# A change to a kernel

A Trainium2 kernel in raw Bass for eight cores. Each change is traced through the code before it is run; then its result is given, and at the end why.

## The inputs

The reference program's inputs, by name, type and shape, before any split over the cores:

~~~text
L0_attn_x: float32 [4, 512, 512]
L0_attn_Wqk_w: float32 [128, 512]
L0_attn_Wqk_b: float32 [128]
L0_attn_Wv_w: float32 [64, 512]
L0_attn_Wv_b: float32 [64]
L0_attn_Wo_w: float32 [512, 64]
L0_attn_Wo_b: float32 [512]
L0_ffn_base_W: float32 [512, 512]
L0_ffn_base_b: float32 [512]
L0_ffn_router_W: float32 [15, 512]
L0_ffn_router_b: float32 [15]
L0_ffn_A: float32 [8, 16, 512]
L0_ffn_B: float32 [8, 512, 16]
L0_ffn_expert_map: int32 [15]
L0_c: float32 [4, 512]
L0_wmod: float32 [512, 3072]
L1_attn_wq: float32 [512, 512]
L1_attn_wk: float32 [512, 128]
L1_attn_wv: float32 [512, 128]
L1_attn_wo: float32 [512, 512]
L1_ffn_W: float32 [512, 512]
L1_ffn_b: float32 [512]
L1_ffn_Wq: float32 [256, 512]
L1_ffn_Wk: float32 [256, 512]
L1_ffn_A: float32 [8, 16, 512]
L1_ffn_Bm: float32 [8, 512, 16]
L1_c: float32 [4, 512]
L1_wmod: float32 [512, 3072]
~~~

## The kernel

This version passes the check below. Parts that the changes do not touch are left out, as marked.

~~~python
import concourse.bass as bass
from concourse import mybir
from contextlib import ExitStack
F32 = mybir.dt.float32
F32R = mybir.dt.float32r
BF16 = mybir.dt.bfloat16
I32 = mybir.dt.int32
ALU = mybir.AluOpType
ACT = mybir.ActivationFunctionType
AX = mybir.AxisListType
CORES = 8
P = 128
D = 512
N = 512
TT = N // P
CH = D // P
OWN = P // 2
NQ = TT * OWN
UT = NQ // P
EPS = 1e-5
GATE_MIN = 0.25
NEG = -1e30
BIG = 3e38
NMAP = 15
E, R, DK = 8, 16, 32
LORA_SCALE0 = 2.0
RING = 2
H0, HD0 = 8, 8
KV, REP, HD1 = 8, 4, 16
STEPS = 4
BLK = 32
STACK = 3 * BLK
JW = 4
MAX_AT, MAX_STEP = STACK, 48
HALF = P // 2
HEADS1 = HALF // HD1
PAD = HALF - HD0
KW = [NQ - OWN * kt for kt in range(TT)]
KOFF = [REP * sum(KW[:kt]) for kt in range(TT)]
PRW = REP * sum(KW)
KM1 = [(0, 0, 1), (1, 0, 1), (0, 1, 1), (1, 1, 1), (2, 0, 2), (3, 0, 2)]
QM1 = [(k, pr, ts) for pr in range(2) for k in range(2) for ts in ((3,), (2,), (0, 1))]
UNITS0 = H0 * TT
LAG = 2
LATE = 2
BETWEEN0 = [(3, "mx", 1), (6, "mx", 2), (7, "gate", 0, 0), (11, "gate", 0, 1), (14, "mx", 3), (15, "mod", 0, 3),
            (19, "mod", 0, 4), (22, "mx", 4), (23, "mod", 1, 0)]
UNITS1 = KV * len(KM1)
BETWEEN1 = [(0, "q", 2), (1, "mx", 0, 1), (1, "q", 3), (4, "sk", 1, 2), (5, "sq", 2, 0), (6, "sq", 2, 1),
            (8, "mx", 1, 0), (9, "sk", 1, 3), (10, "mx", 1, 1), (11, "sq", 3, 0), (12, "sq", 3, 1), (20, "mx", 2, 0), (22, "mx", 2, 1), (32, "mx", 3, 0), (34, "mx", 3, 1)]
MOD_ORDER = [0, 1, 2, 5, 3, 4]
def job_table():
    table, jobs, reads_done = {}, {}, {}
    def add(job, bank, reads=1):
        n, r = jobs.get(bank, 0), reads_done.get(bank, 0)
        table[job] = (bank, n, r, r + reads)
        jobs[bank], reads_done[bank] = n + 1, r + reads
    add("mod0.0", "A"), add("mod0.1", "T")
    for c, bank in enumerate(("X0", "X1", "X2", "K0")):
# ... lines 60 to 62 left out
    for n in range(STEPS * 2 * TT):
        add(f"x0.{n}", f"X{n % 3}")
        add(f"e0.{n}", f"K{n % 2}")
    add("mx0.0", "T")
    for _, what, *which in BETWEEN0:
        add(f"mx0.{which[0]}" if what == "mx" else f"{what}{which[0]}.{which[1]}", "T")
    add("pv0.0", "A", 2), add("pv0.1", "K2", 2)
    add("mod1.1", "T"), add("gate1.0", "T")
    for q, bank in enumerate(("X1", "X2", "K0", "K1")):
        add(f"y0.{q}", bank)
    for c, bank in enumerate(("A", "K2", "X0", "X1")):
        add(f"t1.{c}", bank)
    add("ar0.0", "X2", 2), add("ar0.1", "K0", 2)
    for q, bank in enumerate(("K1", "K2", "A", "X0")):
# ... lines 77 to 79 left out
    for c, bank in enumerate(("X2", "K0", "X1", "K1")):
# ... lines 81 to 102 left out
def ahead0(unit):
    return min(UNITS0, 6 + 2 * (unit + 1), 13 + unit)
def ahead1(unit):
    return min(STEPS * len(QM1), 10 + 4 * (unit + 1), 12 + unit + unit // 2)
JOBS = job_table()
GATES = (2, 5)
MOD_JOBS = [f"gate{layer}.{GATES.index(kind)}" if kind in GATES else f"mod{layer}.{kind}"
            for layer in range(2) for kind in MOD_ORDER]
BANKS = ["X0", "X1", "X2", "K0", "K1", "K2", "T", "A"]
def build(nc, t):
    with ExitStack() as ctx:
        def sb(name, shape, dt=F32):
            return ctx.enter_context(nc.sbuf_tensor(name, shape, dt))
        def sem(name):
            return ctx.enter_context(nc.semaphore(name))
        x = sb("x", [P, TT, D])
        xq = sb("xq", [P, UT, D])
# ... lines 120 to 122 left out
        QS = sb("QS", [P, STEPS, REP // 2, TT, 2 * OWN], F32R)
        KS = sb("KS", [P, KV, N], F32R)
        PR = sb("PR", [P, 2, PRW])
        vals = sb("vals", [P, PAD + TT * KV * P])
        strips = vals[:, PAD:].rearrange("p (t h w) -> p t h w", t=TT, h=KV)
        oT0 = sb("oT0", [H0 * HD0 + 1, N])
        oT1 = sb("oT1", [P, REP, NQ])
        sums = sb("sums", [HALF, N])
# ... lines 131 to 141 left out
        wo1 = sb("wo1", [P, CH, D])
# ... lines 143 to 150 left out
        consts = sb("consts", [P, 9])
        head_rows0, head_rows1, max_rows, bqk = consts[:, 0:4], consts[:, 4:6], consts[:, 6:8], consts[:, 8:9]
        maskq = sb("maskq", [P, N])
        maskk_f = sb("maskk_f", [P, P])
        maskk = sb("maskk", [P, P], BF16)
        ident = sb("ident", [P, P])
        identb = sb("identb", [P, P], BF16)
        pick = sb("pick", [P, P // BLK, 7 * BLK], F32R)
        ones = sb("ones", [P, P])
        fours = sb("fours", [P, P])
        epscol = sb("epscol", [P, 1])
        half = sb("half", [P, 1])
        c_in = sb("c_in", [P, 2 * CH])
# ... lines 164 to 185 left out
        def max_column(buffer, odd, k, j):
            return max_parts[buffer][:, j:j + 1, 0, k, 1 + odd].bitcast(F32)
# ... lines 188 to 194 left out
        qp_lo = hTL[:, 0:2, :].rearrange("p c (g n) -> p (c g) n", g=2)
        qk_hi, qk_lo = hTR, hTL
        QSf = QS[:, :, :, :, :].rearrange("p g r (u t) n -> p (g r u) (t n)", u=2)
        h3R, h3L = QSf[:, 0:CH, :], QSf[:, CH:2 * CH, :]
        wQK, wA1 = wq1, wk1
        junk = [w[:, :, :].rearrange("p c n -> p (c n)") for w in (wqk0, war)]
        hw = oT1[:, 0:2, :].rearrange("p a (t n) -> p (a t) n", t=2)
        hwT = oT1[:, 2:4, :].rearrange("p a (t n) -> p (a t) n", t=2)
        ps = {k: ctx.enter_context(nc.psum_tensor(k, [P, 512], F32)) for k in BANKS}
        full = {k: sem(f"full_{k}") for k in BANKS}
        read = {k: sem(f"read_{k}") for k in BANKS}
        ld = {k: sem(f"ld_{k}") for k in ("c", "x0", "x1", "x2", "x3", "consts", "qkv0", "wo0", "ffn0", "wbase",
                                          "kvq1", "wo1", "w1", "wqk1", "a1", "b1", "bias1", "xq", "out")}
        ld_mod = [sem(f"ld_mod{n}") for n in range(RING)]
        ld_first = [[sem(f"ld_first{n}_{c}") for c in range(CH)] for n in range(RING)]
        s_mstep, s_msum = sem("mod_step"), sem("mod_summed")
        s_init = sem("init")
        s_const = sem("const")
        s_rows = sem("max_rows_set")
# ... lines 214 to 222 left out
        s_pv = sem("values_done")
# ... lines 224 to 226 left out
        def bank(job):
            return ps[JOBS[job][0]]
        def free(eng, job):
            b, _, r, _ = JOBS[job]
            if r:
                eng.wait_ge(read[b], r)
        def filled(eng, job):
            b, n, _, _ = JOBS[job]
            eng.wait_ge(full[b], n + 1)
        def drained(eng, job, short=0):
            b, _, _, r = JOBS[job]
            eng.wait_ge(read[b], r - short)
        def fill(job):
            return full[JOBS[job][0]]
        def drain(job):
            return read[JOBS[job][0]]
        LN_TILES = [TT, TT, TT, UT]
        LN_AT = [sum(LN_TILES[:p]) for p in range(4)]
        XN_TILES = [n - (p > 0) for p, n in enumerate(LN_TILES)]
        BY_PE = {1: (0, 2)}
        XN_AT = [sum(XN_TILES[:p]) for p in range(5)]
        HT_AT = {1: 0, 3: CH}
        def column_parts(u):
            return [slice(0, D // 2), slice(D // 2, D)] if u == UT - 1 else [slice(0, D)]
        block = ctx.enter_context(nc.Block())
        @block.sync
        def _(sp):
            def chunks(w):
                return w.rearrange("(c p) n -> p c n", p=P)
            def row_to_all(dst, v, s):
                sp.dma_start(dst, v.rearrange("(a n) -> a n", a=1).to_broadcast([P, v.shape[0]])).then_inc(s, 16)
            def load_mod(layer, i):
                n = 6 * layer + i
                kind = MOD_ORDER[i]
                if n < RING:
                    for c in range(CH):
                        sp.dma_start(wmod[:, n, c, :], t["wmod0"][c * P:(c + 1) * P, kind * D:(kind + 1) * D])\
                            .then_inc(ld_first[n][c], 16)
                    return
                sp.wait_ge(s_msum, n - RING + 1)
                sp.dma_start(wmod[:, n % RING, :, :], chunks(t[f"wmod{layer}"])[:, :, kind * D:(kind + 1) * D])\
                    .then_inc(ld_mod[n % RING], 16)
# ... lines 269 to 273 left out
            load_mod(0, 1)
            sp.dma_start(wqk0[:, :, :], chunks(t["wqk0"])).then_inc(ld["qkv0"], 16)
            sp.dma_start(wv0[:, :, :], chunks(t["wv0"])).then_inc(ld["qkv0"], 16)
            row_to_all(bv[:, :], t["bv0"], ld["qkv0"])
            load_mod(0, 2)
            sp.dma_start(wo0[:, :], t["wo0"]).then_inc(ld["wo0"], 16)
            load_mod(0, 3)
            sp.dma_start(wbase[:, :, :], chunks(t["wbase"])).then_inc(ld["wbase"], 16)
            load_mod(0, 4)
            load_mod(0, 5)
            sp.dma_start(war[:, :, :], chunks(t["war"])).then_inc(ld["ffn0"], 16)
            sp.dma_start(wB[:, :], t["wB0"]).then_inc(ld["ffn0"], 16)
            row_to_all(bias[:, :], t["bbase"], ld["ffn0"])
            row_to_all(brout[:, :], t["brout"], ld["ffn0"])
            row_to_all(emap[:, :], t["emap"], ld["ffn0"])
            sp.wait_ge(s_init, 1)
            sp.dma_start(maskq[:, N - P:N], t["maskq"]).then_inc(ld["consts"], 16)
            sp.dma_start(maskk_f[:, :], t["maskk"]).then_inc(ld["consts"], 16)
            for i in range(3):
                load_mod(1, i)
            sp.dma_start(wk1[:, :, :], chunks(t["wk1"])).then_inc(ld["kvq1"], 16)
            sp.dma_start(wq1[:, :, :], chunks(t["wq1"])).then_inc(ld["kvq1"], 16)
            sp.dma_start(wv1[:, :, :], chunks(t["wv1"])).then_inc(ld["kvq1"], 16)
            sp.dma_start(wo1[:, :, :], chunks(t["wo1"])).then_inc(ld["wo1"], 16)
            for i in range(3, 6):
                load_mod(1, i)
            sp.wait_ge(s_wlo, CH)
            sp.dma_start(wbase[:, :, :], chunks(t["wW1"])).then_inc(ld["w1"], 16)
            sp.wait_ge(s_bg, 1)
            row_to_all(bias[:, :], t["b1"], ld["bias1"])
            filled(sp, "y1.3")
            sp.dma_start(wB[:, :], t["wB1"]).then_inc(ld["b1"], 16)
            for q in range(TT):
                drained(sp, f"y1.{q}")
            for odd in range(2):
                sp.dma_start(xq[odd * OWN:(odd + 1) * OWN, :, :], x[0:OWN, odd::2, :]).then_inc(ld["xq"], 16)
            filled(sp, "q1.1")
            sp.dma_start(wQK[:, :, :], chunks(t["wQK1"])).then_inc(ld["wqk1"], 16)
            filled(sp, "k1")
            sp.dma_start(wA1[:, :, :], chunks(t["wA1"])).then_inc(ld["a1"], 16)
            for u in range(UT):
                parts = column_parts(u)
                for i, part in enumerate(parts):
                    drained(sp, f"y3.{u}", len(parts) - 1 - i)
                    sp.dma_start(t["out"][u * P:(u + 1) * P, part], xq[:, u, part]).then_inc(ld["out"], 16)
            sp.wait_ge(ld["out"], 16 * (UT + 1))
        @block.gpsimd
        def _(gp):
            gp.memset(maskq[:, :], 0.0).then_inc(s_init, 1)
            gp.memset(ident[:, :], 0.0).then_inc(s_init, 1)
            gp.memset(epscol[:, :], EPS).then_inc(s_init, 1)
            gp.memset(half[:, :], -0.5).then_inc(s_init, 1)
            gp.wait_ge(s_init, 4)
            gp.affine_select(out=ident[:, :], in_=ident[:, :], compare_op=ALU.not_equal, fill=1.0, base=0,
                             pattern=[[-1, P]], channel_multiplier=1).then_inc(s_init, 1)
            gp.memset(ones[:, :], 1.0).then_inc(s_init, 1)
            gp.memset(pick[:, :, :].bitcast(F32), 0.0).then_inc(s_init, 1)
            gp.memset(mpad[:, :, :].bitcast(F32), 0.0).then_inc(s_init, 1)
            gp.memset(vals[:, :], 0.0).then_inc(s_init, 1)
            gp.wait_ge(s_init, 9)
            gp.memset(strips[:, :, :, HALF:HALF + HD0], float(H0 * HD0) ** 0.5).then_inc(s_init, 1)
            def deviation(p, q):
                n = LN_AT[p] + q
                gp.wait_ge(s_stats, n + 1)
                gp.tensor_tensor(vareps[:, q:q + 1], mv[:, q, 1:2], epscol[:, :], ALU.add).then_inc(s_var, 1)
                gp.wait_ge(s_var, n + 1)
                gp.tensor_tensor(rstd[:, q:q + 1], vareps[:, q:q + 1], half[:, :], ALU.pow).then_inc(s_rstd, 1)
                if q == XN_TILES[p]:
                    return
                gp.wait_ge(s_rstd, n + 1)
                gp.tensor_scalar(shifts[:, q:q + 1], mv[:, q, 0:1], rstd[:, q:q + 1], -1.0, ALU.mult, ALU.mult).then_inc(s_shift, 1)
            def bounded_gate(layer, which):
                job, n = f"gate{layer}.{which}", 2 * layer + which
                g = gate[:, which, :]
                drained(gp, job)
                gp.tensor_scalar(gsign[:, :], g, 0.0, 0.5, ALU.is_ge, ALU.subtract).then_inc(s_gstep, 1)
                gp.wait_ge(s_gstep, 3 * n + 1)
                gp.tensor_tensor(g, g, gsign[:, :], ALU.mult).then_inc(s_gstep, 1)
                gp.wait_ge(s_gstep, 3 * n + 2)
                gp.tensor_scalar(g, g, 2 * GATE_MIN, None, ALU.max).then_inc(s_gstep, 1)
                gp.wait_ge(s_gstep, 3 * n + 3)
                gp.tensor_tensor(g, g, gsign[:, :], ALU.mult).then_inc(s_gate, 1)
                gp.wait_ge(s_gate, n + 1)
            def gated(w, which, s):
                gp.tensor_tensor(w, w, gate[0:w.shape[0], which, :], ALU.mult).then_inc(s, 1)
            def gated_bias():
                gp.tensor_tensor(gbias[:, :], bias[:, :], gate[:, 1, :], ALU.mult).then_inc(s_bg, 1)
            def split(w, hi, lo, made, s_hi, s_lo):
                for c in range(CH):
                    gp.tensor_copy(hi[:, c, :], w[:, c, :]).then_inc(s_hi, 1)
                for c in range(CH):
                    gp.wait_ge(s_hi, made + c + 1)
                    gp.tensor_tensor(lo[:, c, :], w[:, c, :], hi[:, c, :].bitcast(F32), ALU.subtract).then_inc(s_lo, 1)
            gp.wait_ge(s_init, 10)
            for q in range(TT):
                deviation(0, q)
# ... lines 370 to 377 left out
            gp.wait_ge(s_wg, CH)
            split(wbase, w_hi, w_lo, 0, s_whi, s_wlo)
            gated(wB[:, :], 1, s_wg)
            gated_bias()
            for q in range(TT):
                deviation(1, q)
            gp.memset(strips[:, :, :, HALF:HALF + HD1], 1.0).then_inc(s_init, 1)
            def low_parts(p, lo, hi, src):
                for c in range(CH):
                    gp.wait_ge(s_hhi, HT_AT[p] + c + 1)
                    gp.tensor_tensor(lo[:, c, :], src[:, c, :], hi[:, c, :].bitcast(F32), ALU.subtract).then_inc(s_hlo, 1)
            low_parts(1, hTL, hTR, hT)
            gp.wait_ge(s_bg, 1)
# ... lines 391 to 397 left out
            bounded_gate(1, 1)
            gp.wait_ge(ld["wo1"], 16)
            for c in range(CH):
                gated(wo1[:, c, :], 0, s_wog)
            gp.wait_ge(ld["w1"], 16)
            for c in range(CH):
                gated(wbase[:, c, :], 1, s_wg)
            gp.wait_ge(s_wg, 2 * CH + 1)
            drained(gp, "y1.3")
            split(wbase, w_hi, w_lo, CH, s_whi, s_wlo)
            gp.wait_ge(ld["b1"], 16)
            gated(wB[:, :], 1, s_wg)
            gp.wait_ge(ld["bias1"], 16)
            gated_bias()
            gp.wait_ge(ld["wqk1"], 16)
            filled(gp, f"sq1.{STEPS - 1}.1")
            split(wQK, qk_hi, qk_lo, 0, s_qkhi, s_qklo)
# ... lines 415 to 420 left out
            for u in range(UT):
                gp.tensor_tensor(xq[:, u, :], xq[:, u, :], gbias[:, :], ALU.add).then_inc(s_xb, 1)
        def between(table, unit, modulation, gate_sum, maxima, queries=None, key_stack=None, query_stack=None):
            for at, what, *which in table:
                if at == unit:
                    {"mod": modulation, "gate": gate_sum, "mx": maxima, "q": queries, "sk": key_stack, "sq": query_stack}[what](*which)
        def modulated_scale(layer, p):
            kind = 3 * (p % 2)
            return modc[:, layer, kind, :], modc[:, layer, kind + 1, :]
        def scale_made(eng, p):
            for kind in (3 * (p % 2), 3 * (p % 2) + 1):
                drained(eng, f"mod{p // 2}.{kind}")
        @block.scalar
        def _(act):
            def modulation(layer, kind):
                job = f"mod{layer}.{kind}"
                filled(act, job)
                act.activation(modc[:, layer, kind, :], bank(job)[:, 0:CH], ACT.Identity, bias=ones[:, 0:1] if kind % 3 else 0.0)\
                    .then_inc(drain(job), 1)
            def gate_sum(layer, which):
                job = f"gate{layer}.{which}"
                filled(act, job)
                if layer:
                    act.wait_ge((s_wog, s_bg)[which], 1)
                act.activation(gate[:, which, :], bank(job)[:, :], ACT.Copy).then_inc(drain(job), 1)
            def modulated(p, c):
                shift, scale = modulated_scale(p // 2, p)
                scale_made(act, p)
                filled(act, f"t{p}.{c}")
                act.activation(hT[:, c, :], bank(f"t{p}.{c}")[:, :], ACT.Identity,
                               scale=scale[:, c:c + 1], bias=shift[:, c:c + 1]).then_inc(drain(f"t{p}.{c}"), 1)
            def normalised(p, tokens):
                for q in range(LN_TILES[p]):
                    if q in BY_PE.get(p, ()):
                        job = f"y{p - 1}.{q}"
                        act.wait_ge(s_bn, LN_AT[p] + q + 1)
                        copy(tokens[:, q, :], job, bank(job)[:, :])
                    if q == XN_TILES[p]:
                        break
                    if q in BY_PE.get(p, ()):
                        drained(act, job)
                    act.wait_ge(s_shift, XN_AT[p] + q + 1)
                    act.activation(xn[:, q, :], tokens[:, q, :], ACT.Identity, scale=rstd[:, q:q + 1], bias=shifts[:, q:q + 1])\
                        .then_inc(s_xn, 1)
            def copy(dst, job, src):
                act.activation(dst, src, ACT.Copy).then_inc(drain(job), 1)
            def key_stack(layer, job, heads, rows):
                for h in heads:
                    act.activation(KS[0:STACK, h, :], bank(job)[0:STACK, :], ACT.Identity,
                                   scale=rows[0:STACK, h % rows.shape[1]:h % rows.shape[1] + 1]).then_inc(drain(job), 1)
            act.wait_ge(ld["c"], 16)
            act.activation(c_e[:, :], c_in[:, :], ACT.Exp, scale=-1.0).then_inc(s_silu_e, 1)
# ... lines 473 to 482 left out
            filled(act, "qk0")
            act.activation(part_hi, bank("qk0")[:, :], ACT.Identity, bias=bqk).then_inc(drain("qk0"), 1)
            filled(act, "sk0.0")
            key_stack(0, "sk0.0", range(4), head_rows0)
# ... lines 487 to 489 left out
            for s in (2, 3):
                copy(QS0[0:STACK, s, :], "sq0.1", bank("sq0.1")[0:STACK, :])
            def maxima0(i):
                job, s = f"mx0.{i}", max(i - 1, 0)
                filled(act, job)
                copy(QS0[STACK:P, s, :], job, bank(job)[STACK:P, :])
            maxima0(0)
            for u in range(UNITS0):
                h, kt = u // TT, u % TT
                if kt == 0 and h >= 2:
                    act.wait_ge(s_pv, h - 1)
                filled(act, f"e0.{u}")
                act.activation(PR[:, h % 2, kt * N:(kt + 1) * N], bank(f"e0.{u}")[:, :], ACT.Exp).then_inc(drain(f"e0.{u}"), 1)
                between(BETWEEN0, u, modulation, gate_sum, maxima0)
            normalised(1, x)
            modulation(1, 1)
            for c in (0, 2):
                modulated(1, c)
            gate_sum(1, 0)
            act.wait_ge(s_lg, 1)
            act.activation(lg[:, :, 0:NMAP], lg[:, :, 0:NMAP], ACT.Exp).then_inc(s_ex, 1)
# ... lines 511 to 518 left out
            def queries_high(i):
                filled(act, f"q1.{i}")
                copy(qp_hi[:, 2 * i:2 * i + 2, :], f"q1.{i}", bank(f"q1.{i}")[:, :].rearrange("p (g n) -> p g n", g=2))
            def queries(g):
                if g % 2:
                    queries_high(g // 2)
            def key_stack1(layer, g):
                filled(act, f"sk1.{g}")
                key_stack(1, f"sk1.{g}", (2 * g, 2 * g + 1), head_rows1)
            def query_stack1(g, i):
                job = f"sq1.{g}.{i}"
                filled(act, job)
                copy(QS[0:STACK, g, i, :, :].rearrange("p t (a n) -> p t a n", a=2), job,
                     bank(job)[0:STACK, :].rearrange("p (a t n) -> p t a n", a=2, t=TT))
# ... lines 533 to 540 left out
            def maxima1(g, pr):
                job = f"mx1.{g}.{pr}"
                filled(act, job)
                copy(QS[STACK:P, g, pr, :, :].rearrange("p t n -> p (t n)"), job, bank(job)[STACK:P, :])
            maxima1(0, 0)
            for u in range(UNITS1):
                kh = u // len(KM1)
                kt, pr, n_pr = KM1[u % len(KM1)]
                if u % len(KM1) == 0 and kh >= 2:
                    before = kh - 2
                    if before % HEADS1 == HEADS1 - 1:
                        for bank_pr in range(2):
                            filled(act, f"pv1.{before // HEADS1}.{bank_pr}")
                    else:
                        act.wait_ge(s_pv, H0 - LATE + 1 + before - before // HEADS1)
                filled(act, f"e1.{u}")
                o, w = KOFF[kt] + pr * 2 * KW[kt], n_pr * 2 * KW[kt]
                act.activation(PR[:, kh % 2, o:o + w], bank(f"e1.{u}")[:, 0:w], ACT.Exp, scale=HD1 ** -0.5)\
                    .then_inc(drain(f"e1.{u}"), 1)
                between(BETWEEN1, u, modulation, gate_sum, maxima1, queries, key_stack1, query_stack1)
            def modulated3(c):
                shift, scale = modulated_scale(1, 3)
                scale_made(act, 3)
                job = f"t3.{c % 2}"
                filled(act, job)
                act.activation(hT[:, c, 0:NQ], bank(job)[:, (c // 2) * NQ:(c // 2 + 1) * NQ], ACT.Identity,
                               scale=scale[:, c:c + 1], bias=shift[:, c:c + 1]).then_inc(drain(job), 1)
            modulation(1, 4)
            act.wait_ge(ld["xq"], 32)
            normalised(3, xq)
            modulation(1, 3)
# ... lines 572 to 576 left out
            act.wait_ge(s_lg, 2)
            act.activation(lg[:, 0:UT, 0:E], lg[:, 0:UT, 0:E], ACT.Exp, scale=float(DK) ** -0.5).then_inc(s_ex, 1)
            filled(act, "w3")
            copy(hwT[:, 0:UT, :].rearrange("p t n -> p (t n)"), "w3", bank("w3")[:, 0:UT * P])
        @block.vector
        def _(dve):
            steps = [0]
            def step(ins):
                ins.then_inc(s_step, 1)
                steps[0] += 1
                dve.wait_ge(s_step, steps[0])
            def statistics(p, q, src):
                n = LN_AT[p] + q
                dve.bn_stats(st[:, q, :], src).then_inc(s_bn, 1)
                dve.wait_ge(s_bn, n + 1)
                dve.bn_aggr(mv[:, q, :], st[:, q, :]).then_inc(s_stats, 1)
            def residual(dst, job):
                filled(dve, job)
                dve.tensor_tensor(dst, dst, bank(job)[:, :], ALU.add).then_inc(drain(job), 1)
            def norm(p, tokens, jobs):
                for q in range(LN_TILES[p]):
                    src = tokens[:, q, :]
                    if q in BY_PE.get(p, ()):
                        filled(dve, jobs[q])
                        src = bank(jobs[q])[:, :]
                    elif jobs:
                        if p == 2:
                            dve.wait_ge(s_xb, q + 1)
                        residual(tokens[:, q, :], jobs[q])
                        drained(dve, jobs[q])
                    else:
                        dve.wait_ge(ld[f"x{q}"], 16)
                    statistics(p, q, src)
                if q < XN_TILES[p]:
                    return
                dve.wait_ge(s_rstd, LN_AT[p] + q + 1)
                dve.tensor_scalar(xn[:, q, :], tokens[:, q, :], mv[:, q, 0:1], rstd[:, q:q + 1], ALU.subtract, ALU.mult)\
                    .then_inc(s_xn_last, 1)
            def modulated(p, c, src, dst, job):
                shift, scale = modulated_scale(p // 2, p)
                scale_made(dve, p)
                filled(dve, job)
                dve.tensor_scalar(dst, src, scale[:, c:c + 1], shift[:, c:c + 1], ALU.mult, ALU.add).then_inc(drain(job), 1)
            def maxima_split(n, buffer, odd, heads, before):
                if before:
                    filled(dve, before)
                v = max_parts[buffer]
                dve.tensor_reduce(v[:, :, 0, heads, 0], v[:, :, 0, heads, 1 + odd:2 + odd].bitcast(F32), AX.X, ALU.max,
                                  negate=True).then_inc(s_mhi, 1)
                dve.wait_ge(s_mhi, n + 1)
                dve.tensor_reduce(v[:, :, 1, heads, 0].bitcast(F32), v[:, :, 0, heads, 0:2 + odd:1 + odd].bitcast(F32), AX.X, ALU.add,
                                  negate=True).then_inc(s_mlo, 1)
# ... lines 629 to 643 left out
            def modulation(layer, kind):
                for c in range(CH):
                    mod_part(layer, kind, c)
# ... lines 647 to 668 left out
            def query_rows0(s):
                dve.tensor_copy(QS0[0:STACK, s, :], bank("sq0.0")[0:STACK, :]).then_inc(drain("sq0.0"), 1)
            query_rows0(0)
            query_rows0(1)
# ... lines 673 to 675 left out
            for n in range(UNITS0):
# ... lines 677 to 679 left out
                dve.tensor_reduce(max_column(s % 2, 0, k, qt), bank(job)[:, :], AX.X, ALU.max)\
                    .then_inc(drain(job), 1)
                if n == TT + 1:
                    filled(dve, "v0")
                    dve.wait_ge(s_init, 10)
                    dve.tensor_tensor(strips[:, :, :, 0:HD0], bank("v0")[:, 0:TT * H0 * HD0].rearrange("p (t h d) -> p t h d", t=TT, h=H0),
                                      bv[:, None, :].rearrange("p a (h d) -> p a h d", h=H0).to_broadcast([P, TT, H0, HD0]), ALU.add)\
                        .then_inc(drain("v0"), 1)
                if n == TT - 1 or n % (2 * TT) == 2 * TT - 1:
                    for last in range(n - 2, n + 1):
# ... lines 690 to 700 left out
            dve.tensor_copy(maskk[:, :], maskk_f[:, :]).then_inc(s_const, 1)
            dve.wait_ge(ld["ffn0"], 16 * 5)
            step(dve.tensor_copy(emapf[:, :], emap[:, :]))
            for e in range(E):
                ins = dve.tensor_scalar(onehot[:, e, :], emapf[:, :], float(e), LORA_SCALE0, ALU.is_equal, ALU.mult)
            step(ins)
            for j in range(2):
                job, half = f"pv0.{j}", slice(j * N // 2, (j + 1) * N // 2)
                filled(dve, job)
                dve.reciprocal(sums[:, half], bank(job)[HALF:P, 0:N // 2]).then_inc(drain(job), 1)
                drained(dve, job, 1)
                dve.tensor_tensor(oT0[0:HALF, half], bank(job)[0:HALF, 0:N // 2], sums[:, half], ALU.mult).then_inc(drain(job), 1)
            norm(1, x, [f"y0.{q}" for q in range(TT)])
            for c in (1, 3):
                modulated(1, c, bank(f"t1.{c}")[:, :], hT[:, c, :], f"t1.{c}")
            for c in range(CH):
                drained(dve, f"t1.{c}")
                dve.tensor_copy(hTR[:, c, :], hT[:, c, :]).then_inc(s_hhi, 1)
            ar = [bank(f"ar0.{j}")[:, 0:2 * (E * R + NMAP)].rearrange("p (j n) -> p j n", j=2) for j in range(2)]
            for j in range(2):
                filled(dve, f"ar0.{j}")
                dve.tensor_tensor(lg[:, 2 * j:2 * j + 2, 0:NMAP], ar[j][:, :, E * R:],
                                  brout[:, None, :].to_broadcast([P, 2, NMAP]), ALU.add).then_inc(drain(f"ar0.{j}"), 1)
            for j in range(2):
                drained(dve, f"ar0.{j}", 1)
# ... lines 726 to 733 left out
            step(ins)
            dve.reciprocal(lrec[:, :], lsum[:, :]).then_inc(s_step, 1)
            steps[0] += 1
            for q in range(TT):
# ... lines 738 to 744 left out
            for q in range(TT):
# ... lines 746 to 749 left out
                if q % 2:
                    ins.then_inc(drain(f"ar0.{q // 2}"), 1)
            modulation(1, 5)
            norm(2, x, [f"y1.{q}" for q in range(TT)])
            for c in (1, 3):
                modulated(2, c, bank(f"t2.{c}")[:, :], hT[:, c, :], f"t2.{c}")
            def low_part(job, lo, hi):
                filled(dve, job)
                drained(dve, job, 1)
                src = bank(job)[:, :] if job == "k1" else bank(job)[:, :].rearrange("p (g n) -> p g n", g=2)
                dve.tensor_tensor(lo, src, hi.bitcast(F32), ALU.subtract).then_inc(drain(job), 1)
# ... lines 761 to 838 left out
        def _(pe):
            def modulation(layer, kind):
                job = f"mod{layer}.{kind}"
                n = MOD_JOBS.index(job)
                pe.wait_ge(s_msum, n + 1)
                free(pe, job)
                for m in range(CH):
                    mm = pe.matmul(bank(job)[:, m:m + 1], wsum[:, n % 2, m * P:(m + 1) * P], ones[:, 0:1], start=True, stop=True)
                mm.then_inc(fill(job), 1)
            def gate_sum(layer, which):
                job = f"gate{layer}.{which}"
                n = MOD_JOBS.index(job)
                pe.wait_ge(s_msum, n + 1)
                free(pe, job)
                pe.matmul(bank(job)[:, :], fours[:, :], wsum[:, n % 2, :], start=True, stop=True).then_inc(fill(job), 1)
            IDLE = {0: ("v0", (0, 1, 1, 0)), 1: ("ar0.0", (3, 2, 2, 0)), 2: ("k1", (0, 0, 0, 3))}
            def tile_normalised(p, q):
                if q < XN_TILES[p]:
                    pe.wait_ge(s_xn, XN_AT[p] + q + 1)
                else:
                    pe.wait_ge(s_xn_last, p)
            def keep_clock(job, products):
                free(pe, job)
                for _ in range(products):
                    pe.matmul(bank(job)[:, 0:P], ident[:, :], ident[:, :], start=True, stop=True)
# ... lines 864 to 876 left out
            def stack_high(cols, at_hi, rows, hi):
                pe.matmul(cols, pick[:, rows // BLK, at_hi * BLK:at_hi * BLK + STACK], hi, start=True, stop=False)
            def stack_low(cols, at_lo, rows, lo):
                return pe.matmul(cols, pick[:, rows // BLK, at_lo * BLK:at_lo * BLK + STACK], lo, start=False, stop=True)
            def stack(cols, at_hi, at_lo, rows, hi, lo):
                stack_high(cols, at_hi, rows, hi)
                return stack_low(cols, at_lo, rows, lo)
            Q_HI, Q_LO, K_HI, K_LO = 0, 2, 4, 3
            def query_stack0(s):
                job = f"sq0.{s}"
                free(pe, job)
                stack(bank(job)[0:STACK, :], Q_HI, Q_LO, s * BLK, part_hi, part_lo).then_inc(fill(job), 1)
            def key_stack(layer, s):
                job = f"sk{layer}.{s}"
                free(pe, job)
                first = H0 * HD0 if layer == 0 else 0
                stack(bank(job)[0:STACK, :], K_HI, K_LO, first + s * BLK, part_hi, part_lo).then_inc(fill(job), 1)
            def query_stack1(g, i):
                job = f"sq1.{g}.{i}"
                free(pe, job)
                drained(pe, f"q1.{g // 2}")
                for r in (2 * i, 2 * i + 1):
                    mm = stack(bank(job)[0:STACK, (r % 2) * NQ:(r % 2 + 1) * NQ], Q_HI, Q_LO, r * BLK,
                               qp_hi[:, g, :], qp_lo[:, g, :])
                mm.then_inc(fill(job), 1)
            def query_major0(n):
                h, qt = n // TT, n % TT
                job = f"x0.{n}"
                if qt == 0:
                    drained(pe, f"sk0.{h // 4}", 3 - h % 4)
                    drained(pe, f"sq0.{h // 4}", 1 - h % 4 // 2)
                free(pe, job)
                pe.matmul(bank(job)[:, :], QS0[0:STACK, h // 2, qt * P:(qt + 1) * P], KS[0:STACK, h, :],
                          start=True, stop=True).then_inc(fill(job), 1)
            def maxima_turned0(i):
                job, s = f"mx0.{i}", max(i - 1, 0)
                pe.wait_ge(s_mlo, i + 1)
                free(pe, job)
                for qt in range(TT):
                    mm = pe.transpose(bank(job)[:, qt * P:(qt + 1) * P], mpad[:, s % 2, qt * JW:qt * JW + P].bitcast(F32),
                                      ident[:, :])
                mm.then_inc(fill(job), 1)
            def key_major0(n):
                h, kt = n // TT, n % TT
                job = f"e0.{n}"
                if n % (2 * TT) == 0 or n == TT:
                    drained(pe, f"mx0.{h // 2 + 1 if n else 0}")
                free(pe, job)
                pe.matmul(bank(job)[:, :], KS[:, h, kt * P:(kt + 1) * P], QS0[:, h // 2, :], start=True, stop=True)\
                    .then_inc(fill(job), 1)
            def values0(h, kt, halves):
                if h == 0 and kt == 0:
                    drained(pe, "v0")
                drained(pe, f"e0.{h * TT + kt}")
                at = PAD + (kt * H0 + h) * P - h * HD0
                for j in halves:
                    job = f"pv0.{j}"
                    if h == 0 and kt == 0:
                        free(pe, job)
                    o = kt * N + j * N // 2
                    mm = pe.matmul(bank(job)[:, 0:N // 2], vals[:, at:at + P], PR[:, h % 2, o:o + N // 2],
                                   start=(h == 0 and kt == 0), stop=(h == H0 - 1 and kt == TT - 1))
                    if h == H0 - 1 and kt == TT - 1:
                        mm.then_inc(fill(job), 1)
                if h < H0 - LATE and kt == TT - 1:
                    mm.then_inc(s_pv, 1)
            pe.wait_ge(s_init, 8)
            pe.wait_ge(s_fours, 1)
            keep_clock("v0", 12)
            turned(0)
            modulation(0, 0)
            modulation(0, 1)
# ... lines 949 to 955 left out
            def value_block0(kt):
                w = H0 * HD0
                if kt == 0:
                    free(pe, "v0")
                for c in range(CH):
                    mm = pe.matmul(bank("v0")[:, kt * w:(kt + 1) * w], hT[:, c, kt * P:(kt + 1) * P], wv0[:, c, :],
                                   start=(c == 0), stop=(c == CH - 1))
                if kt == TT - 1:
                    mm.then_inc(fill("v0"), 1)
# ... lines 965 to 983 left out
            maxima_turned0(0)
            pe.wait_ge(s_rows, 2)
            for u in range(UNITS0):
                key_major0(u)
                for n in range(ahead0(u - 1), ahead0(u)):
                    query_major0(n)
                if u >= LAG:
                    h, kt = (u - LAG) // TT, (u - LAG) % TT
                    values0(h, kt, (0, 1) if h < H0 - LATE else (0,))
                between(BETWEEN0, u, modulation, gate_sum, maxima_turned0)
            for kt in range(TT - LAG, TT):
                values0(H0 - 1, kt, (0,))
            for h in range(H0 - LATE, H0):
                for kt in range(TT):
                    values0(h, kt, (1,))
            pe.wait_ge(s_wog, 1)
            for q in range(TT):
                job = f"y0.{q}"
                free(pe, job)
                if q in BY_PE[1]:
                    pe.matmul(bank(job)[:, :], ident[:, :], x[:, q, :], start=True, stop=False)
                drained(pe, f"pv0.{2 * q // TT}")
                pe.matmul(bank(job)[:, :], oT0[:, q * P:(q + 1) * P], wo0[:, :], start=q not in BY_PE[1], stop=True)\
                    .then_inc(fill(job), 1)
            def wide_high(dst, tokens, hi, wh, wl):
                for c in range(CH):
                    pe.matmul(dst, hi[:, c, tokens], wh[:, c, :], start=(c == 0), stop=False)
                    pe.matmul(dst, hi[:, c, tokens], wl[:, c, :], start=False, stop=False)
            def wide_low(dst, tokens, lo, wh, last):
                for c in range(CH):
                    mm = pe.matmul(dst, lo[:, c, tokens], wh[:, c, :], start=False, stop=(last and c == CH - 1))
                return mm
# ... lines 1016 to 1034 left out
            def low_rank0(q):
                pe.matmul(bank(f"y1.{q}")[:, :], hwT[:, q, :], wB[:, :], start=False, stop=True).then_inc(fill(f"y1.{q}"), 1)
# ... lines 1037 to 1063 left out
            def queries1(g):
                job = f"q1.{g // 2}"
                if g % 2 == 0:
                    free(pe, job)
                for c in range(CH):
                    mm = pe.matmul(bank(job)[:, (g % 2) * NQ:(g % 2 + 1) * NQ].rearrange("p (t n) -> p t n", t=TT),
                                   wq1[:, c, g * P:(g + 1) * P], own[c], start=(c == 0), stop=(c == CH - 1))
                if g % 2:
                    mm.then_inc(fill(job), 1)
            def value_block1(kt):
                if kt == 0:
                    free(pe, "v1")
                for c in range(CH):
                    mm = pe.matmul(bank("v1")[:, kt * P:(kt + 1) * P], hT[:, c, kt * P:(kt + 1) * P], wv1[:, c, :],
                                   start=(c == 0), stop=(c == CH - 1))
                if kt == TT - 1:
                    mm.then_inc(fill("v1"), 1)
# ... lines 1081 to 1105 left out
            def maxima_turned1(g, pr):
                job = f"mx1.{g}.{pr}"
                pe.wait_ge(s_mlo, STEPS + 1 + 2 * g + pr + 1)
                free(pe, job)
                for tq in range(TT):
                    mm = pe.transpose(bank(job)[:, tq * P:(tq + 1) * P], mpad[:, pr, tq * JW:tq * JW + P].bitcast(F32), ident[:, :])
                mm.then_inc(fill(job), 1)
            def key_major1(n):
                g, kh = n // nk, n // len(KM1)
                kt, pr, n_pr = KM1[n % len(KM1)]
                job = f"e1.{n}"
                if n % nk in (0, 2):
                    drained(pe, f"mx1.{g}.{pr}")
                free(pe, job)
                dst = bank(job)[:, 0:n_pr * 2 * KW[kt]].rearrange("p (r t n) -> p r t n", r=n_pr, n=2 * OWN)
                pe.matmul(dst, KS[:, kh, kt * P:(kt + 1) * P], QS[:, g, pr:pr + n_pr, kt:TT, :], start=True, stop=False)
                pe.matmul(dst[:, :, 0, :], identb[:, :], maskk[:, None, :].to_broadcast([P, n_pr, 2 * OWN]),
                          start=False, stop=True).then_inc(fill(job), 1)
# ... lines 1124 to 1215 left out
            for u in range(UT):
                wide_low(bank(f"s{u}")[:, :], slice(u * P, (u + 1) * P), h3L, qk_hi, True).then_inc(fill(f"s{u}"), 1)
            pe.wait_ge(s_whi, 2 * CH)
            pe.wait_ge(s_wlo, 2 * CH)
# ... lines 1220 to 1233 left out
def kernel(**inputs):
# ... lines 1235 to 1243 left out
    row = np.arange(P)[:, None]
    in_block = row % BLK
    stacked = row < STACK
    head_rows0 = stacked & (in_block // HD0 == np.arange(4)[None, :])
    head_rows1 = stacked & (in_block // HD1 == np.arange(2)[None, :])
    max_rows = (row >= STACK) & (row < STACK + JW) & (row % 2 == np.arange(2)[None, :])
    shared = {
        "wmod0": g["L0_wmod"], "wmod1": g["L1_wmod"],
        "wqk0": wqk.T, "wv0": g["L0_attn_Wv_w"].T, "bv0": g["L0_attn_Wv_b"],
        "wo0": np.concatenate([g["L0_attn_Wo_w"].T, g["L0_attn_Wo_b"][None, :]], axis=0),
        "wbase": g["L0_ffn_base_W"].T, "bbase": g["L0_ffn_base_b"],
        "war": np.concatenate([g["L0_ffn_A"].reshape(E * R, D).T, g["L0_ffn_router_W"].T], axis=1),
        "brout": g["L0_ffn_router_b"],
        "wB0": g["L0_ffn_B"].transpose(0, 2, 1).reshape(E * R, D),
# ... lines 1258 to 1280 left out
    for name, a in per_core[0].items():
        t[name[3:]] = nc.dram_tensor(name, a.shape, mb.dt.from_np(a.dtype), kind="ExternalInput").ap()
    t["out"] = nc.dram_tensor("out", (NQ, D), F32, kind="ExternalOutput").ap()
    build(nc, t)
    r = run_bass_kernel_spmd(nc, per_core, core_ids=list(range(CORES)))
    halves = [r.results[core]["out"].reshape(TT, OWN, D) for core in range(CORES)]
    samples = [np.stack([halves[2 * b], halves[2 * b + 1]], axis=1).reshape(N, D) for b in range(CORES // 2)]
    return np.stack(samples, axis=0)
~~~

## The check

Each version is built for the chip and then run in the instruction-level simulator with its race detector on. The run must end, and the outputs must be finite and agree with the reference within bounds. A version can fail by a data race, a semaphore race, a deadlock, NaN or inf, wrong values, a read of memory that it has not written, or a refusal by the build. The simulator fills memory that was never written with NaN and refuses most reads of bytes that still belong to an earlier tile.

## Change 1, to the kernel above

~~~diff
--- before.py
+++ after.py
@@ -43,8 +43,14 @@
 UNITS0 = H0 * TT
 LAG = 2
 LATE = 2
+COL = P // 4
+GROUP0 = 3
+SUM0 = GROUP0 * HD0
+BANKS0 = -(-H0 // GROUP0)
+GATHER = (BANKS0 - 1) * SUM0
 BETWEEN0 = [(3, "mx", 1), (6, "mx", 2), (7, "gate", 0, 0), (11, "gate", 0, 1), (14, "mx", 3), (15, "mod", 0, 3),
             (19, "mod", 0, 4), (22, "mx", 4), (23, "mod", 1, 0)]
+RAW0 = {TT * GROUP0 * (b + 1) + LAG + 1: b for b in range(BANKS0 - 1)}
 UNITS1 = KV * len(KM1)
 BETWEEN1 = [(0, "q", 2), (1, "mx", 0, 1), (1, "q", 3), (4, "sk", 1, 2), (5, "sq", 2, 0), (6, "sq", 2, 1),
             (8, "mx", 1, 0), (9, "sk", 1, 3), (10, "mx", 1, 1), (11, "sq", 3, 0), (12, "sq", 3, 1), (20, "mx", 2, 0), (22, "mx", 2, 1), (32, "mx", 3, 0), (34, "mx", 3, 1)]
@@ -66,7 +72,7 @@
     add("mx0.0", "T")
     for _, what, *which in BETWEEN0:
         add(f"mx0.{which[0]}" if what == "mx" else f"{what}{which[0]}.{which[1]}", "T")
-    add("pv0.0", "A", 2), add("pv0.1", "K2", 2)
+    add("pv0.0", "A"), add("pv0.1", "K2"), add("pv0.2", "A"), add("o0", "K2", 4)
     add("mod1.1", "T"), add("gate1.0", "T")
     for q, bank in enumerate(("X1", "X2", "K0", "K1")):
         add(f"y0.{q}", bank)
@@ -154,6 +160,7 @@
         maskk_f = sb("maskk_f", [P, P])
         maskk = sb("maskk", [P, P], BF16)
         ident = sb("ident", [P, P])
+        gather = sb("gather", [P, GATHER + P])
         identb = sb("identb", [P, P], BF16)
         pick = sb("pick", [P, P // BLK, 7 * BLK], F32R)
         ones = sb("ones", [P, P])
@@ -198,13 +205,14 @@
         h3R, h3L = QSf[:, 0:CH, :], QSf[:, CH:2 * CH, :]
         wQK, wA1 = wq1, wk1
         junk = [w[:, :, :].rearrange("p c n -> p (c n)") for w in (wqk0, war)]
+        raw0 = oT1[:, :, :].rearrange("p (b r) n -> p b (r n)", b=2)
         hw = oT1[:, 0:2, :].rearrange("p a (t n) -> p (a t) n", t=2)
         hwT = oT1[:, 2:4, :].rearrange("p a (t n) -> p (a t) n", t=2)
         ps = {k: ctx.enter_context(nc.psum_tensor(k, [P, 512], F32)) for k in BANKS}
         full = {k: sem(f"full_{k}") for k in BANKS}
         read = {k: sem(f"read_{k}") for k in BANKS}
         ld = {k: sem(f"ld_{k}") for k in ("c", "x0", "x1", "x2", "x3", "consts", "qkv0", "wo0", "ffn0", "wbase",
-                                          "kvq1", "wo1", "w1", "wqk1", "a1", "b1", "bias1", "xq", "out")}
+                                          "kvq1", "gather", "wo1", "w1", "wqk1", "a1", "b1", "bias1", "xq", "out")}
         ld_mod = [sem(f"ld_mod{n}") for n in range(RING)]
         ld_first = [[sem(f"ld_first{n}_{c}") for c in range(CH)] for n in range(RING)]
         s_mstep, s_msum = sem("mod_step"), sem("mod_summed")
@@ -277,6 +285,7 @@
             row_to_all(bv[:, :], t["bv0"], ld["qkv0"])
             load_mod(0, 2)
             sp.dma_start(wo0[:, :], t["wo0"]).then_inc(ld["wo0"], 16)
+            sp.dma_start(gather[:, :], t["gather"]).then_inc(ld["gather"], 16)
             load_mod(0, 3)
             sp.dma_start(wbase[:, :, :], chunks(t["wbase"])).then_inc(ld["wbase"], 16)
             load_mod(0, 4)
@@ -331,7 +340,10 @@
             gp.memset(mpad[:, :, :].bitcast(F32), 0.0).then_inc(s_init, 1)
             gp.memset(vals[:, :], 0.0).then_inc(s_init, 1)
             gp.wait_ge(s_init, 9)
-            gp.memset(strips[:, :, :, HALF:HALF + HD0], float(H0 * HD0) ** 0.5).then_inc(s_init, 1)
+            for j in range(GROUP0):
+                at = SUM0 + j - j * HD0
+                ins = gp.memset(strips[:, :, j::GROUP0, at:at + 1], float(H0 * HD0) ** 0.5)
+            ins.then_inc(s_init, 1)
             def deviation(p, q):
                 n = LN_AT[p] + q
                 gp.wait_ge(s_stats, n + 1)
@@ -381,6 +393,7 @@
             gated_bias()
             for q in range(TT):
                 deviation(1, q)
+            gp.memset(strips[:, :, :, HD1:COL], 0.0)
             gp.memset(strips[:, :, :, HALF:HALF + HD1], 1.0).then_inc(s_init, 1)
             def low_parts(p, lo, hi, src):
                 for c in range(CH):
@@ -493,14 +506,24 @@
                 job, s = f"mx0.{i}", max(i - 1, 0)
                 filled(act, job)
                 copy(QS0[STACK:P, s, :], job, bank(job)[STACK:P, :])
+            def raw_copied0(b):
+                filled(act, f"pv0.{b}")
+                copy(raw0[:, b % 2, :], f"pv0.{b}", bank(f"pv0.{b}")[:, :])
             maxima0(0)
             for u in range(UNITS0):
                 h, kt = u // TT, u % TT
                 if kt == 0 and h >= 2:
-                    act.wait_ge(s_pv, h - 1)
+                    before = h - 2
+                    if before % GROUP0 == GROUP0 - 1:
+                        filled(act, f"pv0.{before // GROUP0}")
+                    else:
+                        act.wait_ge(s_pv, before + 1 - before // GROUP0)
                 filled(act, f"e0.{u}")
                 act.activation(PR[:, h % 2, kt * N:(kt + 1) * N], bank(f"e0.{u}")[:, :], ACT.Exp).then_inc(drain(f"e0.{u}"), 1)
                 between(BETWEEN0, u, modulation, gate_sum, maxima0)
+                if u in RAW0:
+                    raw_copied0(RAW0[u])
+            raw_copied0(BANKS0 - 1)
             normalised(1, x)
             modulation(1, 1)
             for c in (0, 2):
@@ -552,7 +575,7 @@
                         for bank_pr in range(2):
                             filled(act, f"pv1.{before // HEADS1}.{bank_pr}")
                     else:
-                        act.wait_ge(s_pv, H0 - LATE + 1 + before - before // HEADS1)
+                        act.wait_ge(s_pv, H0 - BANKS0 + 1 + before - before // HEADS1)
                 filled(act, f"e1.{u}")
                 o, w = KOFF[kt] + pr * 2 * KW[kt], n_pr * 2 * KW[kt]
                 act.activation(PR[:, kh % 2, o:o + w], bank(f"e1.{u}")[:, 0:w], ACT.Exp, scale=HD1 ** -0.5)\
@@ -704,12 +727,12 @@
             for e in range(E):
                 ins = dve.tensor_scalar(onehot[:, e, :], emapf[:, :], float(e), LORA_SCALE0, ALU.is_equal, ALU.mult)
             step(ins)
+            filled(dve, "o0")
             for j in range(2):
-                job, half = f"pv0.{j}", slice(j * N // 2, (j + 1) * N // 2)
-                filled(dve, job)
-                dve.reciprocal(sums[:, half], bank(job)[HALF:P, 0:N // 2]).then_inc(drain(job), 1)
-                drained(dve, job, 1)
-                dve.tensor_tensor(oT0[0:HALF, half], bank(job)[0:HALF, 0:N // 2], sums[:, half], ALU.mult).then_inc(drain(job), 1)
+                half = slice(j * N // 2, (j + 1) * N // 2)
+                dve.reciprocal(sums[:, half], bank("o0")[HALF:P, half]).then_inc(drain("o0"), 1)
+                drained(dve, "o0", 3 - 2 * j)
+                dve.tensor_tensor(oT0[0:HALF, half], bank("o0")[0:HALF, half], sums[:, half], ALU.mult).then_inc(drain("o0"), 1)
             norm(1, x, [f"y0.{q}" for q in range(TT)])
             for c in (1, 3):
                 modulated(1, c, bank(f"t1.{c}")[:, :], hT[:, c, :], f"t1.{c}")
@@ -924,22 +947,28 @@
                 free(pe, job)
                 pe.matmul(bank(job)[:, :], KS[:, h, kt * P:(kt + 1) * P], QS0[:, h // 2, :], start=True, stop=True)\
                     .then_inc(fill(job), 1)
-            def values0(h, kt, halves):
-                if h == 0 and kt == 0:
+            def values0(h):
+                b, j = h // GROUP0, h % GROUP0
+                job = f"pv0.{b}"
+                if h == 0:
                     drained(pe, "v0")
-                drained(pe, f"e0.{h * TT + kt}")
-                at = PAD + (kt * H0 + h) * P - h * HD0
-                for j in halves:
-                    job = f"pv0.{j}"
-                    if h == 0 and kt == 0:
-                        free(pe, job)
-                    o = kt * N + j * N // 2
-                    mm = pe.matmul(bank(job)[:, 0:N // 2], vals[:, at:at + P], PR[:, h % 2, o:o + N // 2],
-                                   start=(h == 0 and kt == 0), stop=(h == H0 - 1 and kt == TT - 1))
-                    if h == H0 - 1 and kt == TT - 1:
-                        mm.then_inc(fill(job), 1)
-                if h < H0 - LATE and kt == TT - 1:
-                    mm.then_inc(s_pv, 1)
+                if j == 0:
+                    free(pe, job)
+                for kt in range(TT):
+                    drained(pe, f"e0.{h * TT + kt}")
+                    at = PAD + (kt * H0 + h) * P - j * HD0
+                    mm = pe.matmul(bank(job)[kt * COL:(kt + 1) * COL, :], vals[:, at:at + COL], PR[:, h % 2, kt * N:(kt + 1) * N],
+                                   start=(j == 0), stop=(j == GROUP0 - 1 or h == H0 - 1))
+                mm.then_inc(fill(job) if j == GROUP0 - 1 or h == H0 - 1 else s_pv, 1)
+            def gathered0(b):
+                if b == 0:
+                    pe.wait_ge(ld["gather"], 16)
+                    free(pe, "o0")
+                drained(pe, f"pv0.{b}")
+                at = GATHER - b * SUM0
+                mm = pe.matmul(bank("o0")[:, :], gather[:, at:at + P], raw0[:, b % 2, :], start=(b == 0), stop=(b == BANKS0 - 1))
+                if b == BANKS0 - 1:
+                    mm.then_inc(fill("o0"), 1)
             pe.wait_ge(s_init, 8)
             pe.wait_ge(s_fours, 1)
             keep_clock("v0", 12)
@@ -987,22 +1016,21 @@
                 key_major0(u)
                 for n in range(ahead0(u - 1), ahead0(u)):
                     query_major0(n)
-                if u >= LAG:
-                    h, kt = (u - LAG) // TT, (u - LAG) % TT
-                    values0(h, kt, (0, 1) if h < H0 - LATE else (0,))
+                if u >= TT and u % TT == LAG - 1:
+                    values0(u // TT - 1)
+                if u == UNITS0 - 2:
+                    for b in range(BANKS0 - 1):
+                        gathered0(b)
                 between(BETWEEN0, u, modulation, gate_sum, maxima_turned0)
-            for kt in range(TT - LAG, TT):
-                values0(H0 - 1, kt, (0,))
-            for h in range(H0 - LATE, H0):
-                for kt in range(TT):
-                    values0(h, kt, (1,))
+            values0(H0 - 1)
+            gathered0(BANKS0 - 1)
             pe.wait_ge(s_wog, 1)
             for q in range(TT):
                 job = f"y0.{q}"
                 free(pe, job)
                 if q in BY_PE[1]:
                     pe.matmul(bank(job)[:, :], ident[:, :], x[:, q, :], start=True, stop=False)
-                drained(pe, f"pv0.{2 * q // TT}")
+                drained(pe, "o0", 2 - 2 * (2 * q // TT))
                 pe.matmul(bank(job)[:, :], oT0[:, q * P:(q + 1) * P], wo0[:, :], start=q not in BY_PE[1], stop=True)\
                     .then_inc(fill(job), 1)
             def wide_high(dst, tokens, hi, wh, wl):
@@ -1247,7 +1275,12 @@
     head_rows0 = stacked & (in_block // HD0 == np.arange(4)[None, :])
     head_rows1 = stacked & (in_block // HD1 == np.arange(2)[None, :])
     max_rows = (row >= STACK) & (row < STACK + JW) & (row % 2 == np.arange(2)[None, :])
+    column, lane = row % COL, np.arange(GATHER + P)[None, :] - GATHER
+    summed_value = (column < SUM0) & (lane == column)
+    summed_weight = (column >= SUM0) & (column < SUM0 + GROUP0) & (lane >= HALF) & ((lane - HALF) // HD0 == column - SUM0)
+    gather = (summed_value | summed_weight).astype(np.float32)
     shared = {
+        "gather": gather,
         "wmod0": g["L0_wmod"], "wmod1": g["L1_wmod"],
         "wqk0": wqk.T, "wv0": g["L0_attn_Wv_w"].T, "bv0": g["L0_attn_Wv_b"],
         "wo0": np.concatenate([g["L0_attn_Wo_w"].T, g["L0_attn_Wo_b"][None, :]], axis=0),
~~~

### Trace

1. Hunks in order.
- Constants: `COL`=32, `GROUP0`=3, `SUM0`=24, `BANKS0`=3, `GATHER`=48, `RAW0`={15:0, 27:1}.
- Job table: `pv0.0` A, `pv0.1` K2, `pv0.2` A with one read each; `o0` K2 with four.
- New SBUF `gather` [128,176] F32; `raw0`, a [128,2,512] view of `oT1`; semaphore `ld["gather"]`; one SP load.
- GpSimd: the sum columns of `strips` move; a zeroing memset is added before layer 1.
- ScalarE: `raw_copied0`, new waits before reusing `PR`, new offset in the layer 1 wait on `s_pv`.
- VectorE: the division reads `o0` instead of `pv0.*`.
- TensorE: `values0(h)` writes four 32-partition strips; `gathered0(b)` is new; loop calls and the `y0` wait change.
- Host: the `gather` matrix.

2. Sum columns. `at = SUM0 + j - j * HD0` gives 24, 17, 10 for heads `j::3`, that is heads 0,3,6 / 1,4,7 / 2,5. `values0` reads from `PAD + (kt * H0 + h) * P - j * HD0`, so strip column c lands at window column c+8j. Values 0..7 land at 8j..8j+7; the sum column lands at 24, 25, 26. Does a window pick up foreign data? For j=2 it spans strip columns -16..15: the preceding strip's 112..127 are zero. For j=1, columns -8..23 hold values, 17 and zeros. The memset of `vals` covers all the rest, so no unwritten byte enters.

3. Only the last of three memsets carries the increment to `s_init` 10. Are the first two covered? The Trainium skill's GPSIMD page says a core starts the next instruction as it finishes its share, and completion needs all eight cores. Completion of the third therefore implies the earlier two. They write disjoint columns, after `gp.wait_ge(s_init, 9)`. VectorE waits for 10 before writing columns 0..7, and TensorE waits for `v0` drained before reading.

4. `values0` matmul: stationary [128,32], moving [128,512], output `bank(job)[kt * COL:(kt + 1) * COL, :]` at partitions 0, 32, 64, 96, one full bank wide. Four groups are open at once in one bank, each with `start=(j == 0)`. Does the start of kt=1 wipe kt=0? The Trainium skill's PSUM page makes the zero region the bank times the quadrants written, and calls groups in different quadrants independent. Each kt is exactly one quadrant. Column tiles at 0/32/64/96 are legal positions. Stops fall at h=2, 5 and 7.

5. Semaphores of `values0`. Increments of `s_pv`: h=0,1,3,4,6, a total of 5; fills at h=2,5,7. ScalarE before head h: h=2 waits 1, h=3 waits 2, h=4 waits `pv0.0` full, h=5 waits 3+1-1=3 (head 3 is the third increment), h=6 waits 4, h=7 waits `pv0.1` full. Each names the head that last read that half of `PR`. Layer 1 then starts from `H0 - BANKS0 + 1`=6, which agrees with 5 increments before it; the passing code had 6 and asked for 7. The body of `values1` is left out, but its counting base is consistent.

6. Progress. `values0(h)` runs at u=5,9,...,29 for h=0..6 and h=7 after the loop. First trip: u=5 needs `e0.0..3` and `v0`, drained by VectorE at n=5; `ahead0(5)`=18 has queued enough X work. ScalarE at u=8 needs `s_pv` 1, given at TensorE u=5. Middle: ScalarE at u=15 needs `pv0.0`, filled at TensorE u=13, which needs only `e0.11`. At u=16 it needs the same fill. Late: ScalarE u=27 copies `pv0.1`, filled at u=25, needing `e0.23`. `key_major0(u)` needs `e0.(u-2)`, always earlier. No cycle appears.

7. `gathered0(0)` and `(1)` at u=30: `free(pe, "o0")` wants `pv0.1`'s read on K2, made by ScalarE after unit 27. `key_major0(30)` needs `e0.28`, later on ScalarE, so the copy is already reachable. The gather load on SP stands before `load_mod(0, 3)` and waits only on the earlier modulation sums. After the loop, `values0(7)` needs `e0.31`; then `gathered0(2)` needs `raw_copied0(2)`, which stands next on ScalarE.

8. `raw0[:, b % 2, :]` reuses slot 0 for b=2. Can ScalarE overwrite it while `gathered0(0)` reads? `raw_copied0(2)` waits for `pv0.2` full, whose increment is on the last matmul of `values0(7)`, issued after both gathers. The Trainium skill's TensorE page states that matmuls start and end in program order. The read is therefore finished. Bank A likewise: `values0(6)` frees `pv0.2` on the read of `pv0.0`.

9. `raw0` against `oT1`'s other views: `hw` and `hwT` are later feed-forward data. TensorE finishes `gathered0(2)` before `o0` fills, and VectorE waits for `o0` before going on to that part. Any view of `oT1` made in left-out lines cannot be judged.

10. Gather arithmetic. `at = 48 - 24b`, output row i has lane i-24b. Value column c goes to i=24b+c: head 3b+c//8, dim c%8, summed over the four row groups. Weight column 24+j goes to rows 64+24b+8j..+7. For b=2, value columns 16..23 would land on rows 64..71, the weight rows of head 0. Do they hold anything? For h=6 they are strip columns 16..23, zero; for h=7 strip columns 8..15, zero, its mark being at 17. They add zero. Weight column 26 at b=2 has lanes 80..87, beyond the window's lane 79. Rows 112..127 get heads 6 and 7. All 64 weight rows are covered, so the reciprocal sees no empty row.

11. Division. `o0` has 4 reads: reciprocal, multiply, reciprocal, multiply. `drained(dve, "o0", 3 - 2 * j)` waits for 1 and then 3 of them, so each multiply follows its reciprocal. `y0.q` waits short 2 for q=0,1 and 0 for q=2,3, matching the halves of `oT0`. The multiply takes one PSUM input. `t1.1` on K2 and `t1.0` on A follow through the table's counts.

12. Layer 1 columns. Marks at 17 and 24 are cleared by the memset of 16..31; the mark at 10 lies inside `HD1`=16 value columns, which layer 1 values occupy, though that write is left out. The memset follows `deviation(1, q)`, whose statistics follow `y0`, after every layer 0 reading of `vals`. Its completion is covered by the next memset's increment.

13. Host and build. `row % COL` is [128,1] and the lane row [1,176], giving a float32 [128,176] array as loaded. `gather` adds 704 bytes per partition; the total cannot be formed. In this diff `half` is rebound only inside the vector function, so GpSimd's `half` is untouched.

14. Nothing found stands as a fault. The riskiest new access is the second writing of `raw0` slot 0, closed by `filled(act, f"pv0.{b}")` behind `values0(H0 - 1)`. Remaining doubt lies in left-out aliases of `oT1`, in space and in the builder's handling of column tiles. The forecast is a pass.

Verdict before the run: it passes the check (chance of passing: 82 in 100).

### Result

The version passed the check.

## Why change 1 passed

A near version deadlocked:

~~~text
DeadlockException: Deadlock detected!
simulate(): machine quiescent with 34 timeline(s) still parked — deadlock:
  core 0 I-103: parked on SemWait { wait: SyncWait { sync_type: semaphore, id: 147, ant_name: Some("mod_summed"), wait_mode: sem_ge_imm, wait_value: Some(10), wait_reg: None }, receive_overhead_ns: 0 }
  core 0 I-1787: parked on SemWait { wait: SyncWait { sync_type: semaphore, id: 113, ant_name: Some("read_K2"), wait_mode: sem_ge_imm, wait_value: Some(4), wait_reg: None }, receive_overhead_ns: 29 }
[cut]
~~~

From that version to this one:

~~~diff
--- before.py
+++ after.py
@@ -508,5 +508,5 @@
                 copy(QS0[STACK:P, s, :], job, bank(job)[STACK:P, :])
             def raw_copied0(b):
-                act.wait_ge(s_pv, min(GROUP0 * (b + 1), H0))
+                filled(act, f"pv0.{b}")
                 copy(raw0[:, b % 2, :], f"pv0.{b}", bank(f"pv0.{b}")[:, :])
             maxima0(0)
@@ -514,5 +514,9 @@
                 h, kt = u // TT, u % TT
                 if kt == 0 and h >= 2:
-                    act.wait_ge(s_pv, h - 1)
+                    before = h - 2
+                    if before % GROUP0 == GROUP0 - 1:
+                        filled(act, f"pv0.{before // GROUP0}")
+                    else:
+                        act.wait_ge(s_pv, before + 1 - before // GROUP0)
                 filled(act, f"e0.{u}")
                 act.activation(PR[:, h % 2, kt * N:(kt + 1) * N], bank(f"e0.{u}")[:, :], ACT.Exp).then_inc(drain(f"e0.{u}"), 1)
@@ -572,5 +576,5 @@
                             filled(act, f"pv1.{before // HEADS1}.{bank_pr}")
                     else:
-                        act.wait_ge(s_pv, H0 + 1 + before - before // HEADS1)
+                        act.wait_ge(s_pv, H0 - BANKS0 + 1 + before - before // HEADS1)
                 filled(act, f"e1.{u}")
                 o, w = KOFF[kt] + pr * 2 * KW[kt], n_pr * 2 * KW[kt]
@@ -956,5 +960,5 @@
                     mm = pe.matmul(bank(job)[kt * COL:(kt + 1) * COL, :], vals[:, at:at + COL], PR[:, h % 2, kt * N:(kt + 1) * N],
                                    start=(j == 0), stop=(j == GROUP0 - 1 or h == H0 - 1))
-                mm.then_inc(s_pv, 1)
+                mm.then_inc(fill(job) if j == GROUP0 - 1 or h == H0 - 1 else s_pv, 1)
             def gathered0(b):
                 if b == 0:
~~~

The place most easily broken is the fill count of a reused bank. `filled` waits for `n + 1` on `full[b]`, where `job_table` counts every `add` on that bank, so each job must increment `full` exactly once. This rule comes from the code. Here `pv0.1` and `o0` share K2, and `pv0.0` and `pv0.2` share A. The new `mm.then_inc(fill(job) if j == GROUP0 - 1 or h == H0 - 1 else s_pv, 1)` gives one fill per job, at h=2, 5 and 7.

The near version sent all eight increments to `s_pv`. Its `s_pv` waits matched those eight, but `pv0.1` never raised `full_K2`. When `gathered0(2)` raised it, the count was still one below what `filled(dve, "o0")` wants, so VectorE stopped.

The message fits. The wait for `read_K2` 4 is likely TensorE inside `y0.0`, before its product with `wo0`, needing the first two of the four `o0` reads; that assumes one earlier K2 read in left-out lines. The wait for `mod_summed` 10 fits the SP load n=11 (`n - RING + 1`); sum 10 is mod1 kind 5, which VectorE makes only after the division. Moving three increments to `full` leaves five on `s_pv`, hence the other recounted waits.

On a chip. No chip run of this version is shown, and a pass in the simulator leaves that open.

The trace in hindsight. Step 5 decided it: increments of `s_pv` at h=0,1,3,4,6, fills at h=2,5,7, and every wait before a `PR` half recounts correctly (1, 2, fill, 3, 4, fill). What it leaves untested is the balance that broke the near version: `filled(dve, "o0")` needs `pv0.1`'s fill on K2 as well as its own. Step 11 says only that `t1.1` and `t1.0` "follow through the table's counts", and step 14 names `raw0` slot 0 as the riskiest access instead. Steps 5, 9, 11 and 12 lean partly on left-out lines (`values1`, other `oT1` uses, `job_table`, layer 1 values). The pass settles, for the simulator, the open doubts about space, aliases of `oT1` and column tiles.

To carry over. When a change adds jobs to a counted bank or moves completion increments between semaphores, count one fill per job in the table, including jobs whose readers wait on something else, and recount every wait on both semaphores.
